# A change to a kernel

A Trainium2 kernel in raw Bass. Each change is traced through the code before it is run; then its result is given, and at the end why.

## The inputs

From the reference program:

~~~python
kernel_name = 'mk_seq_preln_d4_jaxref_r8_bd7ac8'
~~~

The reference program's inputs, by name, type and shape:

~~~text
L0_attn_hidden_states: float32 [8, 512, 128]
L0_attn_q_proj_w: float32 [128, 128]
L0_attn_k_proj_w: float32 [128, 128]
L0_attn_v_proj_w: float32 [128, 128]
L0_attn_b_proj_w: float32 [4, 128]
L0_attn_q_conv_w: float32 [128, 4]
L0_attn_k_conv_w: float32 [128, 4]
L0_attn_v_conv_w: float32 [128, 4]
L0_attn_fir_short_w: float32 [4, 32, 5]
L0_attn_fir_long_w: float32 [4, 32, 64]
L0_attn_fuse_w1: float32 [128, 144]
L0_attn_fuse_b1: float32 [128]
L0_attn_fuse_w2: float32 [4, 128]
L0_attn_fuse_b2: float32 [4]
L0_attn_logit_temp: float32 [1]
L0_attn_res_scale_short: float32 [1]
L0_attn_res_scale_long: float32 [1]
L0_attn_o_norm_w: float32 [32]
L0_attn_o_proj_w: float32 [128, 128]
L0_ffn_Wr: float32 [128, 8]
L0_ffn_br: float32 [8]
L0_ffn_W1: float32 [8, 128, 512]
L0_ffn_W2: float32 [8, 512, 128]
L1_attn_Wq: float32 [4, 128, 128]
L1_attn_Wk: float32 [4, 128, 128]
L1_attn_Wv: float32 [4, 128, 128]
L1_attn_Wo: float32 [4, 128, 128]
L1_attn_bo: float32 [4, 128]
L1_attn_ln1_g: float32 [4, 128]
L1_attn_ln1_b: float32 [4, 128]
L1_attn_W1: float32 [4, 128, 512]
L1_attn_b1: float32 [4, 512]
L1_attn_W2: float32 [4, 512, 128]
L1_attn_b2: float32 [4, 128]
L1_attn_ln2_g: float32 [4, 128]
L1_attn_ln2_b: float32 [4, 128]
L1_ffn_gate_w: float32 [8, 128]
L1_ffn_ln_gamma: float32 [128]
L1_ffn_ln_beta: float32 [128]
L1_ffn_fc1s: float32 [8, 512, 128]
L1_ffn_b1s: float32 [8, 512]
L1_ffn_fc2s: float32 [8, 128, 512]
L1_ffn_b2s: float32 [8, 128]
L2_attn_ln1_g: float32 [128]
L2_attn_ln1_b: float32 [128]
L2_attn_ln2_g: float32 [128]
L2_attn_ln2_b: float32 [128]
L2_attn_rms_in_w: float32 [128]
L2_attn_Wq: float32 [128, 128]
L2_attn_Wk: float32 [128, 128]
L2_attn_Wv: float32 [128, 256]
L2_attn_conv_q_w: float32 [128, 4]
L2_attn_conv_k_w: float32 [128, 4]
L2_attn_conv_v_w: float32 [256, 4]
L2_attn_Wa: float32 [128, 4]
L2_attn_dt_bias: float32 [4]
L2_attn_A_log: float32 [4]
L2_attn_Wb: float32 [128, 4]
L2_attn_Wg: float32 [128, 256]
L2_attn_o_norm_w: float32 [64]
L2_attn_Wo: float32 [256, 128]
L2_attn_W2: float32 [128, 128]
L2_attn_b2: float32 [128]
L2_ffn_wqkv: float32 [2, 128, 1536]
L2_ffn_q_scale: float32 [2, 64]
L2_ffn_k_scale: float32 [2, 64]
L2_ffn_wo: float32 [2, 512, 128]
L2_ffn_ln_g: float32 [2, 128]
L2_ffn_ln_b: float32 [2, 128]
L2_ffn_w1: float32 [2, 128, 682]
L2_ffn_b1: float32 [2, 682]
L2_ffn_w2: float32 [2, 341, 128]
L2_ffn_b2: float32 [2, 128]
L3_attn_W_write: float32 [128, 128]
L3_attn_W_read: float32 [128, 128]
L3_attn_decay: float32 []
L3_attn_log_alpha: float32 []
L3_ffn_Wgate: float32 [128, 8]
L3_ffn_bgate: float32 [8]
L3_ffn_W1: float32 [8, 128, 256]
L3_ffn_b1: float32 [8, 256]
L3_ffn_W2: float32 [8, 128, 256]
L3_ffn_b2: float32 [8, 256]
L3_ffn_Wg: float32 [8, 256, 256]
L3_ffn_bg: float32 [8, 256]
L3_ffn_Wl: float32 [8, 256, 256]
L3_ffn_bl: float32 [8, 256]
L3_ffn_W3: float32 [8, 256, 128]
L3_ffn_b3: float32 [8, 128]
~~~

## The kernel

This version passes the check below. Parts that the changes do not touch are left out, as marked.

~~~python
from contextlib import ExitStack
import numpy as np
import concourse.bass as bass
from concourse import mybir
F32, BF16 = mybir.dt.float32, mybir.dt.bfloat16
ALU = mybir.AluOpType
ACT = mybir.ActivationFunctionType
AX = mybir.AxisListType.X
P = 128
BATCH, SEQ, DIM = 8, 512, 128
TILES = SEQ // P
BANK = 512
# ... lines 13 to 30 left out
    def at(self, name):
        if self.strict:
            return self.steps.sem, self.steps.marks[self.unit, name]
        return self.steps.sem, 1
# ... lines 35 to 45 left out
    def wait_ge(self, sem, value):
        if self.passed.get(sem.name, 0) < value:
            self.passed[sem.name] = value
            if self.real is not None:
                self.real.wait_ge(sem, value)
# ... lines 51 to 92 left out
    def __init__(self, run, stage, b, before=None):
        self.b, self.lane, self.stage, self.before, self.after, self.previous = b, b % LANES, stage, before, None, None
        if before:
            before.after = self
        self.banks = run.banks[self.lane * LANE_BANKS:(self.lane + 1) * LANE_BANKS]
# ... lines 98 to 103 left out
        self.strict, self.banks, self.c = on, banks, None
# ... lines 105 to 122 left out
        for engine in (self.pe, self.act, self.dve, self.pool):
            self.meet(engine)
    def weights_landed(self, name):
        for engine in (self.pe, self.act, self.dve, self.pool):
# ... lines 127 to 152 left out
def in_two_lanes(stage, run, units, lead=1):
# ... lines 154 to 157 left out
class Arena:
    def __init__(self, pieces):
        self.pieces = [list(p) for p in pieces]
    def take(self, *shape):
        n = int(np.prod(shape))
# ... lines 163 to 165 left out
        tensor, at = piece[0], piece[1]
        piece[1], piece[2] = at + n, piece[2] - n
        v = tensor[:, at:at + n]
        if len(shape) > 1:
            names = "abcd"[:len(shape)]
            v = v.rearrange(f"p ({' '.join(names)}) -> p {' '.join(names)}", **{x: s for x, s in zip(names, shape)})
        return v
def pack(parts):
    where, cols, at = {}, [], 0
    for name, a in parts:
        a = np.asarray(a, np.float32)
        full = np.zeros((P, a.shape[1]), np.float32)
        full[:a.shape[0]] = a
        cols.append(full)
        where[name] = (at, a.shape[0], a.shape[1])
        at += a.shape[1]
    return np.ascontiguousarray(np.concatenate(cols, axis=1)), where
class Weights:
    def __init__(self, tensor, where, at=0):
        self.tensor, self.where, self.at = tensor, where, at
    def __call__(self, name, rows=None, cols=None):
        at, r, c = self.where[name]
# ... lines 188 to 190 left out
def constants():
    i = np.arange(P)
    parts = [("ident", np.eye(P)), ("neghalf", np.full((P, 64), -0.5)), ("ones", np.ones((P, P))),
# ... lines 194 to 208 left out
    parts += [("lag", np.maximum(i[None, :] - 1 - i[:, None], 0)), ("place", np.broadcast_to(i[None, :], (P, P))),
# ... lines 210 to 225 left out
def over(view, n):
    m = view.shape[1]
    return view.unsqueeze(2).broadcast_to([view.shape[0], m, n])
def per_tile(view, tiles):
    return view.unsqueeze(1).broadcast_to([view.shape[0], tiles, view.shape[1]])
# ... lines 231 to 233 left out
    return bank[:, :].rearrange("p (t d) -> p t d", d=P)
def cols_of(t):
    return slice(t * P, (t + 1) * P)
MASKS = [("ident", P), ("first", 4 * P), ("later", 4 * P), ("turned", 3 * P), ("band", 192)]
class Masks:
    def __init__(self, tensor):
        self.tensor, self.where, at = tensor, {}, 0
        for name, n in MASKS:
            self.where[name] = (at, at + n)
            at += n
    def __call__(self, name):
        lo, hi = self.where[name]
        return self.tensor[:, lo:hi]
    def start_dve(self, dve, u, c):
        blocks = lambda name: self(name).rearrange("p (b n) -> p b n", n=P)
        dve.tensor_copy(self("ident"), c("ident")).then_inc(*u.dve.step())
        dve.tensor_copy(self("band"), c("band")).then_inc(*u.dve.step())
        for name in ("first", "later", "turned"):
            dve.memset(self(name), 0.0).then_inc(*u.dve.step())
        dve.wait_ge(*u.dve.last())
        dve.memset(blocks("first")[:, 0, :], -1e30).then_inc(*u.dve.step())
        for name in ("first", "later"):
            dve.tensor_copy(blocks(name)[:, 1::2, :], per_tile(c("causal"), 2)).then_inc(*u.dve.step())
        dve.tensor_copy(blocks("turned")[:, 0::2, :], per_tile(c("causal_turned"), 2)).then_inc(*u.dve.step())
def norm_stats(dve, u, src, n, eps, name):
    tiles = src.shape[1]
    for t in range(tiles):
        dve.bn_stats(n.stats[:, t, :], src[:, t, :]).then_inc(*u.dve.step())
    dve.wait_ge(*u.dve.last())
    for t in range(tiles):
        dve.bn_aggr(n.mv[:, t, :], n.stats[:, t, :]).then_inc(*u.dve.step())
    dve.wait_ge(*u.dve.last())
    dve.tensor_scalar(n.rstd, n.mv[:, :, 1], eps, None, ALU.add).then_inc(*u.dve.step(name))
def norm_root(pool, u, c, n, shifted, name):
    pool.wait_ge(*u.dve.at(shifted))
    pool.tensor_tensor(n.rstd, n.rstd, c("neghalf", cols=(0, n.rstd.shape[1])), ALU.pow).then_inc(*u.pool.step(name))
def norm_rows(dve, u, src, dst, n, root, name):
    dve.wait_ge(*u.pool.at(root))
    for t in range(src.shape[1]):
        dve.tensor_scalar(dst[:, t, :], src[:, t, :], n.mv[:, t, 0:1], n.rstd[:, t:t + 1], ALU.subtract,
                          ALU.mult).then_inc(*u.dve.step(name))
class Norm:
    def __init__(self, arena):
        self.stats, self.mv, self.rstd = arena.take(TILES, 6), arena.take(TILES, 2), arena.take(TILES)
def turn(pe, u, c, bank, blocks, name, rows=P):
# ... lines 279 to 284 stand in the diff
    return [v[:, first + t * P:first + (t + 1) * P] for t in range(TILES)]
def log1p_rest(dve, u, e, one_more, rest, name):
    dve.tensor_scalar(one_more, e, 1.0, None, ALU.add).then_inc(*u.dve.step())
    dve.wait_ge(*u.dve.last())
    dve.tensor_scalar(rest, one_more, -1.0, None, ALU.add).then_inc(*u.dve.step())
    dve.wait_ge(*u.dve.last())
    dve.tensor_tensor(rest, e, rest, ALU.subtract).then_inc(*u.dve.step(name))
def ranks(dve, u, eq, pre, n):
    a, b = pre
    dve.memset(a[:, :, 0:1], 0.0).then_inc(*u.dve.step())
    dve.tensor_copy(a[:, :, 1:n], eq[:, :, 0:n - 1]).then_inc(*u.dve.step())
    step = 1
    while step < n:
        dve.wait_ge(*u.dve.last())
        dve.tensor_copy(b[:, :, 0:step], a[:, :, 0:step]).then_inc(*u.dve.step())
        dve.tensor_tensor(b[:, :, step:n], a[:, :, step:n], a[:, :, 0:n - step], ALU.add).then_inc(*u.dve.step())
        a, b = b, a
        step *= 2
    dve.wait_ge(*u.dve.last())
    return a
CHUNK = 2 * P
HALF = BATCH * TILES // 2
REGION = BATCH * SEQ
ROOM = EXPERTS * REGION + (EXPERTS - 1) * CHUNK
ROW = P + 4
SHARE, PLACE = P, P + 1
NOWHERE = CHUNK
MOST_CHUNKS = REGION // CHUNK
ROW_BUFFERS, EXPERT_BUFFERS = 4, 3
BLANK_ROWS = 18
def chunks_of(picks):
    return BATCH * SEQ * picks // CHUNK + EXPERTS - 1
def layout_sort(picks):
    e, wide = np.arange(EXPERTS), lambda v: np.broadcast_to(np.reshape(v, (1, -1)), (P, np.size(v)))
    places = np.arange(BATCH * TILES)[None, :] * P + np.arange(P)[:, None]
    return [("regions", wide(e * REGION)), ("chunk_starts", wide(np.arange(MOST_CHUNKS) * CHUNK)),
            ("up_to", wide(e[None, :] <= e[:, None])), ("chunks", wide(np.arange(chunks_of(picks)))), ("places", places)]
def in_halves(entry, route, run, batches, halves):
    for n, half in enumerate(halves):
        in_two_lanes(entry, run, batches[n * len(batches) // 2:(n + 1) * len(batches) // 2])
        route.pe(run.pe, half)
        route.act(run.act, half)
        route.dve(run.dve, half)
        route.pool(run.pool, half)
class Blank:
    def __init__(self, run, w, arena):
        self.run, self.w, self.rows = run, w, arena.take(BLANK_ROWS, ROW)
# ... lines 332 to 339 left out
        for at in range(0, ROOM // P, BLANK_ROWS):
# ... lines 341 to 343 left out
        self.run, self.w, self.picks, self.n = run, w, picks, chunks_of(picks)
        self.room, self.experts = run.drams["room", name], run.drams["experts", name]
        self.where = run.indices[:, 0:BATCH * TILES * picks].rearrange("p (n t) -> p n t", n=picks)
        at = BATCH * TILES * picks
        self.chunk_row, self.chunk_expert = (run.indices[:, at + n * self.n:at + (n + 1) * self.n] for n in range(2))
        self.earlier, self.ones = (arena.take(P // 2).bitcast(BF16) for _ in range(2))
# ... lines 350 to 352 left out
        self.more, self.before = arena.take(EXPERTS, MOST_CHUNKS), arena.take(EXPERTS, EXPERTS)
# ... lines 354 to 460 left out
def spread_at(start, u):
    sem, value = start[u.lane]
    return sem, value + 32 * (u.b // LANES + 1)
def back_sp(sp, run, spread, Y):
    for lane in range(LANES):
        sp.wait_ge(*run.landed(f"spread{lane}"))
    rows, part, at = spread.rearrange("(t p) d -> p t d", p=P), Y.shape[1] // ROW_BUFFERS, []
    for n in range(ROW_BUFFERS):
        cols = slice(n * part, (n + 1) * part)
        sp.dma_start(Y[:, cols, :], rows[:, cols, :]).then_inc(*run.landing(f"rows{n}"))
        at.append(run.landed(f"rows{n}"))
    return at
HEADS, DK = 4, 32
SMALL, QUARTERS = 32, 4
SMALL_LEVELS = 5
INVERTED = 2 * HEADS
CHUNKS = TILES
def heads_of(v, d=DK):
    return v.rearrange("p t (h d) -> p (t h) d", d=d)
def chunk_heads(v, chunk, d=DK):
    return v[:, chunk, :].rearrange("p (h d) -> p h d", d=d)
def every_head(mask):
    return mask.unsqueeze(1).broadcast_to([P, HEADS, P])
def every_chunk(mask):
    return mask.unsqueeze(1).broadcast_to([P, 2, P])
def pair_of(bank):
    return bank[:, :].rearrange("p (c a n) -> p c a n", c=2, a=2)
def odd_blocks(v, n):
    return v.rearrange("p (b two s) -> p b two s", two=2, s=1 << n)[:, :, 1, :]
def packed(v, n):
    return v.rearrange("p (b s) -> p b s", s=1 << n)
def all_heads(v):
    return v.rearrange("p h n -> p (h n)")
def of_heads(bank, width, d):
    return bank[:, 0:width].rearrange("p (h d) -> p h d", d=d)
def quarter(i):
    return slice(i * SMALL, (i + 1) * SMALL)
def half_of(g):
    return slice(2 * g * SMALL, 2 * (g + 1) * SMALL)
def delta_phases(pair):
    names = [f"score{pair}", f"strict{pair}"]
    for n in range(1, SMALL_LEVELS + 1):
        names += [f"left{pair}_{n}", f"right{pair}_{n}"]
    names += [f"turn{pair}", f"left{pair}_6", f"right{pair}_6", f"wt{pair}"]
# ... lines 505 to 510 stand in the diff
        self.NT, self.AT, self.X, self.XT, self.T1 = (arena.take(2, HEADS, P) for _ in range(5))
        self.WT = arena.take(2, P)
        small, whole = INVERTED * SMALL, lambda v: v.rearrange("p c h n -> p (c h n)")
        blocks = lambda v, n: v.rearrange("p (m n) -> p m n", n=n)
        self.xt_columns, self.x_columns = whole(self.X)[:, 0:small], whole(self.X)[:, small:2 * small]
        self.xt, self.x = blocks(self.xt_columns, SMALL), blocks(self.x_columns, SMALL)
        self.strict = arena.take(INVERTED, 2 * SMALL)
        self.strict_half = [self.strict[:, :, n * SMALL:(n + 1) * SMALL] for n in range(2)]
        self.part = blocks(whole(self.T1)[:, 0:small], SMALL)
        self.x_half, self.part_half = (blocks(whole(v)[:, 2 * small:], 2 * SMALL) for v in (self.X, self.T1))
        self.NT8, self.XT8 = (v.rearrange("p c h n -> p (c h) n") for v in (self.NT, self.XT))
        self.U = [arena.take(HEADS, dv) for _ in range(2)]
        self.S, self.gain = arena.take(HEADS * dv), arena.take(HEADS * dv)
        self.own = c(f"blocks{dv}")
        self.qS = arena.take(HEADS, dv) if scaled else None
    def score_pe(self, pe, u, pair, kT, kbq):
        for hh in range(HEADS):
            part = slice(DK * hh, DK * hh + DK)
            for j in range(2):
                chunk = 2 * pair + j
                made = pe.matmul(u.banks[hh][:, j * 2 * P:(j + 1) * 2 * P], kT[part, chunk, :],
                                 kbq[part, chunk].rearrange("p a n -> p (a n)"))
            made.then_inc(*u.pe.step(f"score{pair}_{hh}"))
        yield f"score{pair}"
        yield f"strict{pair}"
    def start_dve(self, dve, u):
        dve.memset(self.XT, 0.0).then_inc(*u.dve.step())
        dve.memset(self.strict, 0.0).then_inc(*u.dve.step("strict_cleared"))
    def levels_pe(self, pe, u, pair, between):
        b = u.banks
        for n in range(1, SMALL_LEVELS):
            pe.wait_ge(*u.dve.at(f"x{pair}_{n - 1}"))
            if n == 1:
                pe.wait_ge(*u.act.at(f"strict{pair}"))
            for m in range(INVERTED):
                for g in map(half_of, range(2)):
# ... lines 547 to 552 stand in the diff
            for m in range(INVERTED):
                for q in map(quarter, range(QUARTERS)):
                    made = pe.matmul(packed(b[3][q, m * half:(m + 1) * half], n), self.part[q, m, :],
# ... lines 556 to 561 stand in the diff
            for i in (0, 2):
                made = pe.matmul(b[2][quarter(i + 1), m * SMALL:(m + 1) * SMALL], self.NT8[quarter(i), m, quarter(i + 1)],
# ... lines 564 to 569 stand in the diff
        for m in range(INVERTED):
            for i in (0, 2):
                made = pe.matmul(b[3][quarter(i), m * SMALL:(m + 1) * SMALL], self.part[quarter(i + 1), m, :],
# ... lines 573 to 578 stand in the diff
        for m in range(INVERTED):
            made = pe.transpose(b[0][0:half, m * half:(m + 1) * half], self.XT8[0:half, m, 0:half],
# ... lines 581 to 592 stand in the diff
        for m in range(INVERTED):
            made = pe.matmul(b[3][0:half, m * half:(m + 1) * half], self.part_half[half:P, m, :], self.XT8[half:P, m, half:P])
        made.then_inc(*u.pe.step(f"right{pair}_6"))
        next(between, None)
        yield f"right{pair}_6"
    def strict_act(self, act, u, pair):
        for i in range(QUARTERS):
            act.copy(self.strict_half[i % 2][quarter(i)], self.NT8[quarter(i), :, quarter(i)]).then_inc(*u.act.step(f"strict{pair}"))
    def levels_act(self, act, u, pair):
        b, half = u.banks, 2 * SMALL
        for n in range(1, SMALL_LEVELS):
            yield f"left{pair}_{n}"
            yield f"right{pair}_{n}"
        act.wait_ge(*u.dve.at(f"xt{pair}_{SMALL_LEVELS - 1}"))
        for i in (0, 1):
            act.copy(self.XT8[quarter(i), :, quarter(i)], self.xt[quarter(i)]).then_inc(*u.act.step())
        act.wait_ge(*u.pe.at(f"left{pair}_5"))
        act.copy(self.part[quarter(1)], of_heads(b[2], INVERTED * SMALL, SMALL)[quarter(1)]).then_inc(*u.act.step(f"part{pair}_5"))
        for i in (2, 3):
            act.copy(self.XT8[quarter(i), :, quarter(i)], self.xt[quarter(i)]).then_inc(*u.act.step())
        yield f"left{pair}_5"
        act.wait_ge(*u.pe.at(f"right{pair}_5"))
        act.mul(self.XT8[quarter(0), :, quarter(1)], of_heads(b[3], INVERTED * SMALL, SMALL)[quarter(0)], -1.0).then_inc(
            *u.act.step(f"joined{pair}"))
        yield f"right{pair}_5"
        act.wait_ge(*u.pe.at(f"turned{pair}"))
        act.copy(self.x_half[0:half], of_heads(b[0], BANK, half)[0:half]).then_inc(*u.act.step(f"x_half{pair}"))
        yield f"turn{pair}"
        act.wait_ge(*u.pe.at(f"left{pair}_6"))
        act.copy(self.part_half[half:P], of_heads(b[2], BANK, half)[half:P]).then_inc(*u.act.step(f"part_half{pair}"))
        yield f"left{pair}_6"
        yield f"right{pair}_6"
    def level0_dve(self, dve, u, pair):
        dve.wait_ge(*u.act.at(f"strict{pair}"))
        dve.tensor_tensor(self.part, *self.strict_half, ALU.add).then_inc(*u.dve.step())
        dve.wait_ge(*u.dve.last())
        dve.tensor_tensor(self.part, self.part, per_tile(self.c("small0"), INVERTED), ALU.mult).then_inc(*u.dve.step())
        dve.wait_ge(*u.dve.last())
        dve.tensor_tensor(self.xt, per_tile(self.c("small_ident"), INVERTED), self.part, ALU.subtract).then_inc(*u.dve.step())
        dve.wait_ge(*u.dve.last())
        dve.transpose(self.x_columns, self.xt_columns).then_inc(*u.dve.step(f"x{pair}_0"))
    def levels_dve(self, dve, u, pair, between):
        b, half = u.banks, 2 * SMALL
        for n in range(1, SMALL_LEVELS):
# ... lines 637 to 666 left out
        dve.tensor_scalar(self.XT8[0:half, :, half:P], of_heads(b[3], BANK, half)[0:half], -1.0, None, ALU.mult).then_inc(
# ... lines 668 to 682 left out
        bank, dv = u.banks[1], self.dv
# ... lines 684 to 700 left out
    return [("q", w["q_proj_w"].T), ("k", w["k_proj_w"].T), ("v", w["v_proj_w"].T), ("beta", w["b_proj_w"].T),
            ("q_conv", w["q_conv_w"]), ("k_conv", w["k_conv_w"]), ("v_conv", w["v_conv_w"]),
            ("short", w["fir_short_w"].reshape(P, L0_ATTN_SHORT)),
            ("fuse_hidden", w["fuse_w1"][:, :DIM].T), ("fuse_stats", stat_w.reshape(P, P)),
            ("fuse_b1", w["fuse_b1"][:, None]), ("fuse_w2", np.pad(w["fuse_w2"].T, ((0, 0), (0, DK - 4)))), ("fuse_b2", bc(w["fuse_b2"])),
            ("temp", bc(w["logit_temp"])), ("res", bc(np.concatenate([w["res_scale_short"], w["res_scale_long"]]))),
            ("o_norm", np.tile(w["o_norm_w"], HEADS)[:, None]), ("o", w["o_proj_w"].T),
            ("nowhere", BATCH * SEQ + P * np.arange(2)[None, :] + np.arange(P)[:, None])]
def bands_l0_attn(w):
    long = w["fir_long_w"].reshape(P, L0_ATTN_LONG)
    s, t = np.arange(P)[:, None], np.arange(L0_ATTN_LONG)[None, :]
    tap = s - t - 1
    inside = (tap >= 0) & (tap < L0_ATTN_LONG)
    padded = np.concatenate([long, np.zeros((P, 1), np.float32)], axis=1)
    bands = padded[:, np.where(inside, tap, L0_ATTN_LONG)]
    return np.ascontiguousarray(bands.transpose(1, 0, 2).reshape(P, P * L0_ATTN_LONG))
class L0AttnLane:
    def __init__(self, c, arena, vT, shortT, vearly, vrow):
        self.norm, self.delta = Norm(arena), Delta(c, arena, DK, False)
        self.vT, self.shortT, self.longT = vT, shortT, arena.take(SEQ)
        self.vearly, self.vrow, self.lrow = vearly, vrow, vearly
        self.before = {name: arena.take(L0_ATTN_CONV - 1 + SEQ) for name in "qkv"}
        self.stat_rows = arena.take(TILES, HEADS, 32)
        self.z, self.zT = arena.take(TILES, P), arena.take(SEQ)
        self.qrow, self.krow, self.vb, self.kb, self.drow, self.kT = (arena.take(TILES, P) for _ in range(6))
        self.kbq, self.beta = arena.take(TILES, 2, P), arena.take(TILES, HEADS)
        self.ss, self.rn = arena.take(2, L0_ATTN_GROUPS), arena.take(2, L0_ATTN_GROUPS)
        self.logits, self.most = arena.take(L0_ATTN_GROUPS, 4), arena.take(L0_ATTN_GROUPS)
        d = self.delta
        self.conv = {"v": flat(self.drow), "k": flat(self.kT), "q": flat(self.kb)}
        self.shaped = {"v": self.vT[:, L0_ATTN_PAD:], "k": self.longT, "q": self.shortT}
        self.rows = {"v": self.vrow, "k": self.krow, "q": self.qrow}
        self.squares = [flat(self.vb), flat(self.kb), all_heads(d.T1[:, 0]), all_heads(d.T1[:, 1])]
        self.hidden = [all_heads(v[:, n]) for v in (d.X, d.AT) for n in range(2)]
        self.branches = [self.qrow, self.lrow, self.drow, self.vrow]
        self.st4 = self.stat_rows.rearrange("p t h c -> p (t h) c")
        self.lengths = self.stat_rows.rearrange("p t h (n c) -> p (t h) n c", c=4)[:, :, 0:4, 3]
class L0Attn:
    def __init__(self, run, w, arena, X):
        self.run, self.c, self.w, self.X = run, run.c, w, X
        self.bands = arena.take(P, L0_ATTN_LONG)
        self.vT, self.shortT = arena.take(LANES, L0_ATTN_PAD + SEQ), arena.take(LANES, SEQ)
        self.vrows = arena.take(2, LANES, TILES * P)
        rows = [self.vrows[:, a].rearrange("p l (t n) -> p l t n", n=P) for a in range(2)]
# ... lines 745 to 750 stand in the diff
        w, low, temp_inv = self.w, self.low, self.temp_inv
        for m in self.lanes:
            for name in "qkv":
                dve.memset(m.before[name][:, 0:L0_ATTN_CONV - 1], 0.0).then_inc(*u.dve.step())
            dve.memset(m.vT[:, 0:L0_ATTN_PAD], 0.0).then_inc(*u.dve.step())
            dve.memset(m.stat_rows, 0.0).then_inc(*u.dve.step())
            m.delta.start_dve(dve, u)
        dve.tensor_scalar(low, w("temp"), -1.0, None, ALU.mult).then_inc(*u.dve.step())
        dve.wait_ge(*u.dve.last())
        dve.tensor_tensor(low, low, w("temp"), ALU.min).then_inc(*u.dve.step("low"))
        dve.wait_ge(*u.act.at("temp_exp"))
        log1p_rest(dve, u, low, self.one_more, self.rest, "temp_rest")
        dve.wait_ge(*u.act.at("temp_log"))
        dve.tensor_tensor(temp_inv, temp_inv, self.rest, ALU.add).then_inc(*u.dve.step())
        dve.tensor_scalar(low, w("temp"), 0.0, 1e-4, ALU.max, ALU.add).then_inc(*u.dve.step())
        dve.wait_ge(*u.dve.last())
        dve.tensor_tensor(temp_inv, temp_inv, low, ALU.add).then_inc(*u.dve.step())
        dve.wait_ge(*u.dve.last())
        dve.reciprocal(temp_inv, temp_inv).then_inc(*u.dve.step())
    def start_act(self, act, u):
        act.wait_ge(*u.dve.at("low"))
        act.activation(self.low, self.low, ACT.Exp).then_inc(*u.act.step("temp_exp"))
# ... lines 773 to 779 stand in the diff
        turn(pe, u, c, b[0], tiles_of(m.z), "z_turned")
        yield "features"
        pe.wait_ge(*u.act.at("zT"))
        for n, name in enumerate("vkq"):
            pe.matmul(b[1 + n][:, :], w(name), m.zT).then_inc(*u.pe.step(name))
        for t in range(TILES):
            made = pe.matmul(b[0][:, t * HEADS:(t + 1) * HEADS], m.zT[:, cols_of(t)], w("beta"))
        made.then_inc(*u.pe.step("beta"))
        yield "project"
        yield "convolve"
        for n, name in enumerate("vkq"):
            pe.wait_ge(*u.act.at(f"{name}_shaped"))
            turn(pe, u, c, b[1 + n], columns_of(m.shaped[name]), f"{name}_rows")
        turn(pe, u, c, b[0], [m.vT[:, t * P:(t + 1) * P] for t in range(TILES)], "v_early")
        yield "rows"
# ... lines 795 to 800 stand in the diff
        turn(pe, u, c, b[1], tiles_of(m.kb), "kbT")
        turn(pe, u, c, b[2], tiles_of(m.qrow), "qT")
        yield "keys"
        if u.lane == 0:
            self.products = self.products_pe(pe, u)
        products = self.products
        for pair in range(CHUNKS // 2):
            if pair == 0:
                pe.wait_ge(*u.act.at("keyed"))
                pe.wait_ge(*u.act.at("held"))
            else:
                pe.wait_ge(*u.act.at("got1"))
                pe.wait_ge(*u.dve.at("state1"))
            yield from d.score_pe(pe, u, pair, m.kT, m.kbq)
            yield from d.levels_pe(pe, u, pair, products)
            yield from d.wt_pe(pe, u, pair, m.kb)
            for j in range(2):
                chunk = 2 * pair + j
                pe.wait_ge(*u.act.at(f"wt_moved{pair}"))
                if chunk > 0:
                    pe.wait_ge(*u.dve.at(f"state{chunk - 1}"))
                    pe.wait_ge(*u.act.at(f"got{chunk - 1}"))
                else:
                    pe.wait_ge(*u.dve.at("cleared"))
# ... lines 825 to 830 stand in the diff
                for hh in range(HEADS):
# ... lines 832 to 837 stand in the diff
        yield "branches"
        yield "squares"
        pe.wait_ge(*u.act.at("lengths"))
        pe.wait_ge(*u.act.at(f"got{CHUNKS - 1}"))
        turn(pe, u, c, b[2], [m.stat_rows[:, t].rearrange("p h c -> p (h c)") for t in range(TILES)], "statT")
        yield "statistics"
        pe.wait_ge(*u.act.at("statT"))
        for hh in range(HEADS):
            part = (DK * hh, DK * hh + DK)
            pe.matmul(b[hh][:, :], w("fuse_stats", rows=part), m.shortT[part[0]:part[1], :]).then_inc(*u.pe.step(f"gate{hh}"))
        yield "gate"
        for hh in range(HEADS):
            pe.wait_ge(*u.act.at(f"hidden{hh}"))
            made = pe.matmul(b[0][DK * hh:DK * hh + DK, :], w("fuse_w2"), m.hidden[hh])
        made.then_inc(*u.pe.step("logit_rows"))
        yield "hidden"
        pe.wait_ge(*u.act.at("logit_rows"))
        turn(pe, u, c, b[1], columns_of(m.shortT), "logits")
        yield "logits"
        yield "softmax"
        yield "mix"
        pe.wait_ge(*u.dve.at("normed"))
        turn(pe, u, c, b[0], tiles_of(m.qrow), "oT")
        yield "out"
        pe.wait_ge(*u.act.at("oT"))
        for t in range(TILES):
            made = pe.matmul(b[1][:, cols_of(t)], m.longT[:, cols_of(t)], w("o"))
        made.then_inc(*u.pe.step("projected"))
        yield "end"
    def act(self, act, u):
        m, b, w = self.lanes[u.lane], u.banks, self.w
        d = m.delta
        yield "stats"
        act.wait_ge(*u.pe.at("z_turned"))
        act.copy(m.zT, b[0][:, :]).then_inc(*u.act.step("zT"))
        yield "features"
        for n, name in enumerate("vkq"):
            act.wait_ge(*u.pe.at(name))
            act.copy(m.before[name][:, L0_ATTN_CONV - 1:], b[1 + n][:, :]).then_inc(*u.act.step(f"{name}_moved"))
        act.wait_ge(*u.pe.at("beta"))
        act.activation(m.beta, b[0][:, 0:L0_ATTN_GROUPS].rearrange("p (t h) -> p t h", h=HEADS), ACT.Sigmoid).then_inc(
            *u.act.step("beta"))
        yield "project"
        for name in "vkq":
# ... lines 882 to 959 left out
        for at in range(0, P, L0_ATTN_GROUP):
# ... lines 961 to 982 left out
        for _ in range(L0_ATTN_WAIT):
            yield
        for lane, one in enumerate((u, second)):
# ... lines 986 to 993 left out
    def dve(self, dve, u):
        m, b, w, c, x = self.lanes[u.lane], u.banks, self.w, self.c, self.X[:, u.rows, :]
        d = m.delta
# ... lines 997 to 1047 left out
        for _ in filters:
# ... lines 1049 to 1186 left out
        self.run, self.c, self.w, self.X, self.rows, self.logits = run, run.c, w, X, rows, logits
        self.lanes = [EntryLane(arena) for _ in range(LANES)]
# ... lines 1189 to 1248 left out
        logits, at = self.logits[:, u.half, :], self.sort.where[:, 0, u.half]
# ... lines 1250 to 1268 left out
        self.run, self.c, self.sort = run, run.c, sort
        self.lanes = [ChunkLane(run, arena, lane, L0_FFN_FF) for lane in range(LANES)]
# ... lines 1271 to 1344 left out
    for n, at in enumerate(back_sp(run.sp, run, run.drams["spread"], Y)):
# ... lines 1346 to 1415 left out
class L1Attn:
    def __init__(self, run, w, X, Y, lanes, enter):
        self.c, self.masks, self.weights, self.X, self.Y, self.lanes, self.enter = run.c, run.masks, w, X, Y, lanes, enter
# ... lines 1419 to 1429 left out
    def pe(self, pe, u):
# ... lines 1431 to 1439 left out
        for pair, bank in enumerate((b[3], b[0])):
# ... lines 1441 to 1445 left out
        for r in range(2):
# ... lines 1447 to 1455 left out
            for j in range(2):
                made = pe.transpose(b[0][:, cols_of(j)], m.top[r][:, j].rearrange("p h d -> p (h d)"), c("ident"))
# ... lines 1458 to 1464 left out
            if r == 0:
                self.contexts_pe(pe, u, b[1])
                pe.wait_ge(*u.dve.at("queries"))
                for t in range(TILES):
                    made = pe.transpose(b[2][0:L1_ATTN_HALF, cols_of(t)], m.qg[:, t, :], c("ident"))
# ... lines 1470 to 1479 left out
        for t in range(TILES):
            made = pe.transpose(b[0][:, cols_of(t)], m.qm[:, cols_of(t)], c("ident"))
# ... lines 1482 to 1504 left out
    def scores_pe(self, pe, u, r):
        m, b = self.lanes[u.lane], u.banks
        for hh in range(L1_ATTN_LOCAL):
            pe.matmul(b[hh][:, :], self.masks("ident"), self.masks("later" if r else "first"), start=True, stop=False)
# ... lines 1509 to 1514 left out
    def turned_scores_pe(self, pe, u, r):
        m, b = self.lanes[u.lane], u.banks
        first, second = 2 * r, 2 * r + 1
        for hh in range(L1_ATTN_LOCAL):
            pe.matmul(b[hh][:, 0:3 * P], self.masks("ident"), self.masks("turned"), start=True, stop=False)
# ... lines 1520 to 1569 left out
        for pair, bank in enumerate((b[3], b[0])):
# ... lines 1571 to 1615 left out
        for pair, bank in enumerate((b[3], b[0])):
# ... lines 1617 to 1737 left out
    lanes = [L1AttnLane(arena) for _ in range(LANES)]
# ... lines 1739 to 1769 left out
        self.run, self.c, self.w, self.X, self.rows, self.scores = run, run.c, w, X, rows, scores
        self.lanes = [L1EntryLane(arena) for _ in range(LANES)]
# ... lines 1772 to 1829 left out
        run, by_row = self.run, lambda dram: dram.rearrange("(t p) c -> p t c", p=P)
# ... lines 1831 to 1838 left out
        self.c, self.w, self.scores, self.banks = run.c, w, scores, run.banks
# ... lines 1840 to 1843 left out
        self.earlier, self.ones = (arena.take(P // 2).bitcast(BF16) for _ in range(2))
# ... lines 1845 to 1925 left out
        self.run, self.choice, self.whole, self.lists, self.chunks = run, choice, whole, lists, None
# ... lines 1927 to 1980 left out
        self.run, self.c, self.w, self.lists, self.chunks = run, run.c, w, lists, chunks
        self.lanes = [L1ChunkLane(arena) for _ in range(LANES)]
# ... lines 1983 to 2065 left out
    run.pool.wait_ge(*run.landed("l1_rows"))
    run.pool.wait_ge(*run.landed("l1_kept"))
    for e in range(LANES):
        for k in range(2):
            lists.hot_dve(run.dve, e, k)
            lists.list_pe(run.pe, e, k)
        lists.index_dve(run.dve, e)
        lists.fetch_pool(run.pool, e)
    in_two_lanes(chunks, run, tiles)
    run.sp.wait_ge(*run.landed("l1_kept"))
    back_sp(run.sp, run, run.drams["spread"], X)
L2_ATTN_CONV, L2_ATTN_DV = 4, 64
L2_ATTN_VAL = HEADS * L2_ATTN_DV
L2_ATTN_GROUPS = TILES * HEADS
def layout_l2_attn(w):
    bc = lambda v: np.broadcast_to(np.reshape(v, (1, -1)), (P, np.size(v)))
    parts = [("q", w["Wq"]), ("k", w["Wk"]), ("v", w["Wv"]), ("ab", np.concatenate([w["Wa"], w["Wb"]], axis=1)),
             ("gate", w["Wg"]), ("q_conv", w["conv_q_w"]), ("k_conv", w["conv_k_w"]),
             ("v_conv0", w["conv_v_w"][:P]), ("v_conv1", w["conv_v_w"][P:]), ("o0", w["Wo"][:P]), ("o1", w["Wo"][P:]),
             ("w2", w["W2"]), ("b2", bc(w["b2"])), ("ln1_g", bc(w["ln1_g"])), ("ln1_b", bc(w["ln1_b"])),
             ("dt", bc(w["dt_bias"])), ("A", bc(w["A_log"])), ("o_norm", np.tile(w["o_norm_w"], 2)[:, None])]
    return parts + [(c, w[c][:, None]) for c in ("rms_in_w", "ln2_g", "ln2_b")]
L2_ATTN_CONVS = [("q", 0, "q_conv"), ("k", 0, "k_conv"), ("v", 0, "v_conv0"), ("v", 1, "v_conv1")]
class L2AttnLane:
    def __init__(self, c, arena):
        self.norm, self.delta = Norm(arena), Delta(c, arena, L2_ATTN_DV, True)
        self.before = [arena.take(L2_ATTN_CONV - 1 + SEQ) for _ in range(2)]
        self.z, self.a, self.hT = arena.take(TILES, P), arena.take(TILES, P), arena.take(SEQ)
        self.qrow, self.krow, self.kb, self.kT = (arena.take(TILES, P) for _ in range(4))
        self.vrow, self.gates, self.orow = (arena.take(TILES, L2_ATTN_VAL) for _ in range(3))
        self.kbq = arena.take(TILES, 2, P)
        self.gt, self.gtm = arena.take(2, HEADS, P), arena.take(2, HEADS, P)
        self.conv = [all_heads(v) for v in (self.gt[:, 0], self.gt[:, 1], self.gtm[:, 0], self.gtm[:, 1])]
        self.steps = [self.a, self.delta.T1[:, 0]]
        self.beta, self.g, self.log = (arena.take(TILES, HEADS) for _ in range(3))
        self.low, self.one_more, self.rest = (arena.take(TILES, HEADS) for _ in range(3))
        self.dec = arena.take(2 * L2_ATTN_GROUPS + TILES)
        self.from_start, self.to_end = self.dec[:, 0:L2_ATTN_GROUPS], self.dec[:, L2_ATTN_GROUPS:2 * L2_ATTN_GROUPS]
        self.whole = self.dec[:, 2 * L2_ATTN_GROUPS:]
        self.ss, self.rn = arena.take(2, L2_ATTN_GROUPS), arena.take(2, L2_ATTN_GROUPS)
        self.wide = self.orow[:, 0:2, :].rearrange("p a b -> p (a b)")
        self.gflat, self.by_beta = self.g.rearrange("p t h -> p (t h)"), self.beta.rearrange("p t h -> p (t h)")
class L2Attn:
    def __init__(self, run, w, arena, X):
# ... lines 2110 to 2115 stand in the diff
        for m in self.lanes:
            m.delta.start_dve(dve, u)
            for before in m.before:
                dve.memset(before[:, 0:L2_ATTN_CONV - 1], 0.0).then_inc(*u.dve.step())
# ... lines 2120 to 2126 stand in the diff
        yield "affine"
        pe.wait_ge(*u.dve.at("scaled"))
        turn(pe, u, c, b[0], tiles_of(m.a), "a_turned")
        yield "features"
        pe.wait_ge(*u.act.at("hT"))
        for t in range(TILES):
            made = pe.matmul(b[3][:, t * 8:(t + 1) * 8], m.hT[:, cols_of(t)], w("ab"))
        made.then_inc(*u.pe.step("ab"))
        for n in range(3):
            name, half, _ = L2_ATTN_CONVS[n]
            pe.matmul(b[n][:, :], w(name, cols=(half * P, half * P + P)), m.hT).then_inc(*u.pe.step(f"project{n}"))
        yield "project"
        pe.wait_ge(*u.act.at("beta"))
        pe.wait_ge(*u.dve.at("biased"))
        pe.matmul(b[3][:, :], w("v", cols=(P, 2 * P)), m.hT).then_inc(*u.pe.step("project3"))
        for n in range(2):
            pe.wait_ge(*u.act.at(f"moved{n}"))
            for j in range(2):
                made = pe.matmul(b[n][:, j * L2_ATTN_VAL:(j + 1) * L2_ATTN_VAL], m.hT[:, cols_of(2 * n + j)], w("gate"))
            made.then_inc(*u.pe.step(f"gate{n}"))
        yield "convolve"
        pe.wait_ge(*u.act.at("moved2"))
        pe.wait_ge(*u.dve.at("wide"))
        pe.matmul(b[2][:, 0:L2_ATTN_GROUPS], c("tri_incl"), m.gflat)
        pe.matmul(b[2][:, L2_ATTN_GROUPS:2 * L2_ATTN_GROUPS], c("after"), m.gflat)
        for t in range(TILES):
            at = 2 * L2_ATTN_GROUPS + t
            made = pe.matmul(b[2][:, at:at + 1], m.wide[:, cols_of(t)], c("ones", cols=(0, 1)))
        made.then_inc(*u.pe.step("decays"))
        yield "decays"
        pe.wait_ge(*u.act.at("gate1"))
        pe.wait_ge(*u.act.at("decays"))
        for n in (0, 1, 2, 3):
            conv = (n + 2) % 4
# ... lines 2161 to 2166 stand in the diff
        turn(pe, u, c, b[2], tiles_of(m.qrow), "qT")
        yield "keys"
        pe.wait_ge(*u.act.at("keyed"))
        for pair in range(CHUNKS // 2):
            if pair > 0:
                pe.wait_ge(*u.dve.at("got1"))
            for j in range(2):
                pe.wait_ge(*u.dve.at(f"steps{pair}_{j}"))
                pe.matmul(b[2 + j][:, :], c("after"), flat(m.steps[j])).then_inc(*u.pe.step(f"between{pair}_{j}"))
            yield f"between{pair}"
            pe.wait_ge(*u.act.at(f"between{pair}_1"))
            yield from d.score_pe(pe, u, pair, m.kT, m.kbq)
            yield from d.levels_pe(pe, u, pair, iter(()))
            yield from d.wt_pe(pe, u, pair, m.kb)
            for j in range(2):
                chunk = 2 * pair + j
                pe.wait_ge(*u.act.at(f"wt_moved{pair}"))
                if chunk > 0:
                    pe.wait_ge(*u.dve.at(f"state{chunk - 1}"))
                else:
# ... lines 2187 to 2192 stand in the diff
                if j > 0:
                    pe.wait_ge(*u.dve.at(f"got{chunk - 1}"))
# ... lines 2195 to 2200 stand in the diff
        for n in range(2):
            turn(pe, u, c, b[n], [m.orow[:, t, n * P:(n + 1) * P] for t in range(TILES)], f"oT{n}")
        yield "out rows"
        pe.wait_ge(*u.act.at("oT1"))
        for t in range(TILES):
            for n in range(2):
                made = pe.matmul(b[2][:, cols_of(t)], m.conv[n][:, cols_of(t)], w(f"o{n}"), start=n == 0, stop=n == 1)
        made.then_inc(*u.pe.step("projected"))
        yield "out"
        pe.wait_ge(*u.dve.at("a2"))
        turn(pe, u, c, b[3], tiles_of(m.a), "a2_turned")
        yield "norm"
        pe.wait_ge(*u.act.at("hT2"))
        for t in range(TILES):
            made = pe.matmul(b[0][:, cols_of(t)], m.hT[:, cols_of(t)], w("w2"))
        made.then_inc(*u.pe.step("forward"))
        yield "end"
    def act(self, act, u):
        m, b, w = self.lanes[u.lane], u.banks, self.w
        d = m.delta
        yield "stats"
        yield "again"
        act.wait_ge(*u.dve.at("affine"))
        act.activation(m.kb, m.a, ACT.Square).then_inc(*u.act.step("a_squares"))
        yield "affine"
        act.wait_ge(*u.pe.at("a_turned"))
        act.activation(m.hT, b[0][:, :], ACT.Identity, scale=w("rms_in_w")).then_inc(*u.act.step("hT"))
        yield "features"
        act.wait_ge(*u.pe.at("ab"))
        ab = b[3][:, 0:TILES * 8].rearrange("p (t c) -> p t c", c=8)
        act.activation(m.beta, ab[:, :, HEADS:8], ACT.Sigmoid).then_inc(*u.act.step("beta"))
        for n in range(2):
            act.wait_ge(*u.pe.at(f"project{n}"))
            act.copy(m.before[n][:, L2_ATTN_CONV - 1:], b[n][:, :]).then_inc(*u.act.step(f"moved{n}"))
        act.wait_ge(*u.dve.at("low"))
        act.activation(m.low, m.low, ACT.Exp).then_inc(*u.act.step("rate_exp"))
        yield "project"
        act.wait_ge(*u.dve.at("rate_rest"))
        act.activation(m.log, m.one_more, ACT.Ln).then_inc(*u.act.step("rate_log"))
        for n in (2, 3):
            act.wait_ge(*u.pe.at(f"project{n}"))
            act.wait_ge(*u.dve.at(f"convolved{n - 2}"))
            act.copy(m.before[n - 2][:, L2_ATTN_CONV - 1:], b[n][:, :]).then_inc(*u.act.step(f"moved{n}"))
        for n in range(2):
# ... lines 2245 to 2314 left out
    def dve(self, dve, u):
        m, b, w, c, x = self.lanes[u.lane], u.banks, self.w, self.c, self.X[:, u.rows, :]
        d = m.delta
# ... lines 2318 to 2486 left out
def layout_l2_ffn(w):
    parts = []
    for n in range(L2_FFN_DEPTH):
        bc = lambda v: np.broadcast_to(v[None, :], (P, v.shape[0]))
# ... lines 2491 to 2502 left out
def every_head64(v):
    return v.unsqueeze(1).broadcast_to([P, L2_FFN_HEADS, v.shape[1]])
# ... lines 2505 to 2521 left out
class L2Ffn:
    def __init__(self, run, w, arena, X, Y, lanes, enter):
        self.c, self.masks, self.weights, self.X, self.Y, self.lanes, self.enter = run.c, run.masks, w, X, Y, lanes, enter
# ... lines 2525 to 2551 left out
    def pe(self, pe, u):
# ... lines 2553 to 2558 left out
        for t in range(TILES):
# ... lines 2560 to 2567 left out
            for n, bank in enumerate((b[3], b[2])):
                pe.wait_ge(*u.dve.at(f"rotated{t}_{n}"))
                pe.wait_ge(*u.act.at(f"v{t}"))
                for j in range(L2_FFN_PAIRS):
                    made = pe.transpose(bank[:, cols_of(j)], m.cos[:, n, cols_of(j)], c("ident"))
# ... lines 2573 to 2620 left out
    def scores_pe(self, pe, u, t, group):
        m = self.lanes[u.lane]
        at, lo = self.keys_of(t)
        both = [bank[:, 0:2 * (L2_FFN_SPAN - lo)].rearrange("p (j c) -> p j c", j=2) for bank in u.banks[0:2]]
        for side in range(2):
            pe.matmul(both[side], self.masks("ident"), per_tile(self.masks("band")[:, lo:L2_FFN_SPAN], 2), start=True, stop=False)
# ... lines 2627 to 2631 left out
    def turn_pe(self, pe, u, t, group, n):
# ... lines 2633 to 2638 left out
        for side in ((0, 1) if t else (1,)):
            for hh in range(4):
                made = pe.transpose(u.banks[2 + side][:, cols_of(hh)], m.probs[n % 2][:, hh, side * P:(side + 1) * P],
                                    self.c("ident"))
# ... lines 2643 to 2838 left out
    lanes = [L2FfnLane(arena) for _ in range(LANES)]
# ... lines 2840 to 2856 left out
class L3Attn:
    def __init__(self, run, w, arena, X):
        self.run, self.c, self.w, self.X = run, run.c, w, X
        self.e, self.one_more, self.rest, self.lg, self.chunk_decay, self.alpha = (arena.take(1) for _ in range(6))
        self.decay_to, self.from_start, self.to_end, self.read = arena.take(P), arena.take(P), arena.take(1), arena.take(P)
        self.lanes = [L3AttnLane(arena) for _ in range(LANES)]
    def powers_act(self, act, u):
# ... lines 2864 to 2870 left out
        act.activation(self.from_start, c("place"), ACT.Exp, scale=lg).then_inc(*u.act.step())
# ... lines 2872 to 2979 left out
def experts_l3_ffn(w):
    out = np.zeros((EXPERTS, P, L3_FFN_COLUMNS), np.float32)
    def put(name, a):
        at, n = L3_FFN_PARTS[name]
        out[:, 0:a.shape[1], at:at + n] = a
# ... lines 2985 to 3000 left out
        self.high, self.both = arena.take(HALF), arena.take(HALF)
# ... lines 3002 to 3070 left out
        self.run, self.c, self.sort = run, run.c, sort
        self.lanes = [L3ChunkLane(run, arena, lane) for lane in range(LANES)]
# ... lines 3073 to 3077 left out
        at, n = L3_FFN_PARTS[name]
# ... lines 3079 to 3091 left out
        for name, bank in (("two", b[2]), ("one", b[1])):
# ... lines 3093 to 3097 left out
        for name, bank in (("gate", b[0]), ("lin", b[1])):
# ... lines 3099 to 3191 left out
def program(run, mem, x, consts, packs, places):
    widths = [a.shape[1] for a in packs]
# ... lines 3194 to 3198 left out
    run.masks.start_dve(run.dve, Unit(run, "masks", 0), run.c)
    for n, (_, _, stage) in enumerate(STAGES):
# ... lines 3201 to 3207 left out
        spare = [(side, used, side.shape[1] - used) for side, used in
# ... lines 3209 to 3211 left out
def build(nc, x, consts, consts_at, packs, places, drams):
    ctx = ExitStack()
    with ctx:
        def sbuf(name, columns):
            return ctx.enter_context(nc.sbuf_tensor(name, [P, columns], F32))
        psum = [ctx.enter_context(nc.psum_tensor(f"banks_lane{lane}", [P, LANE_BANKS * BANK], F32)) for lane in range(LANES)]
        banks = [psum[b // LANE_BANKS][:, (b % LANE_BANKS) * BANK:(b % LANE_BANKS + 1) * BANK] for b in range(8)]
# ... lines 3219 to 3225 left out
        C = sbuf("constants", consts.shape[1])
        wide = [max([a.shape[1] for a in packs[n::2]], default=1) for n in range(2)]
        sides = [sbuf(f"weights_{n}", wide[n]) for n in range(2)]
        work_columns = SBUF_COLUMNS - X.shape[1] * DIM - consts.shape[1] - sum(wide) - sum(n for _, n in MASKS) // 2
# ... lines 3230 to 3233 left out
        masks = ctx.enter_context(nc.sbuf_tensor("masks", [P, sum(n for _, n in MASKS)], mybir.dt.bfloat16))
        marks = {}
        for engines in (None, nc):
            run = Run(engines, sems, marks, banks)
            run.c, run.psum, run.masks = Weights(C, consts_at), psum, Masks(masks)
            run.drams, run.indices, run.chunk_places = drams, indices, chunk_places
            program(run, mem, x, consts, packs, places)
def kernel(**inputs):
# ... lines 3242 to 3244 left out
    for prefix, layout, _ in STAGES:
        own = {k[len(prefix):]: np.asarray(v) for k, v in inputs.items() if k.startswith(prefix)}
        a, at = pack(layout(own))
# ... lines 3248 to 3259 left out
    dram = {k: nc.dram_tensor(k, list(a.shape), F32, kind="ExternalInput").ap() for k, a in arrays.items()}
# ... lines 3261 to 3271 left out
~~~

## The check

Each version is built for the chip and then run in the instruction-level simulator with its race detector on. The run must end, and the outputs must be finite and agree with the reference within bounds. A version can fail by a data race, a semaphore race, a deadlock, NaN or inf, wrong values, a read of memory that it has not written, or a refusal by the build. The simulator fills memory that was never written with NaN and refuses most reads of bytes that still belong to an earlier tile.

## Change 1, to the kernel above

~~~diff
--- before.py
+++ after.py
@@ -279,6 +279,9 @@
     for t, block in enumerate(blocks):
         done = pe.transpose(bank[0:rows, t * P:(t + 1) * P], block, c("ident"))
     done.then_inc(*u.pe.step(name))
+def keep_busy(pe, masks, place, n):
+    for _ in range(n):
+        pe.matmul(place, masks("ident"), masks("later")[:, 0:place.shape[1]], start=True, stop=True)
 def tiles_of(v):
     return [v[:, t, :] for t in range(TILES)]
 def columns_of(v, first=0):
@@ -505,6 +508,7 @@
     for chunk in (2 * pair, 2 * pair + 1):
         names += [f"u{chunk}", f"out{chunk}"]
     return names
+FILL_SMALL, FILL_JOIN, FILL_VALUES, FILL_ENTRY = 3, 4, 3, 8
 class Delta:
     def __init__(self, c, arena, dv, scaled):
         self.c, self.dv, self.width = c, dv, HEADS * dv
@@ -547,6 +551,7 @@
                     made = pe.matmul(b[2][g, m * SMALL:(m + 1) * SMALL], self.strict[g, m, :], self.x[g, m, :])
             made.then_inc(*u.pe.step(f"left{pair}_{n}"))
             next(between, None)
+            keep_busy(pe, self.masks, b[3][:, BANK // 2:], FILL_SMALL)
             yield f"left{pair}_{n}"
             pe.wait_ge(*u.dve.at(f"part{pair}_{n}"))
             half = SMALL // 2
@@ -556,6 +561,7 @@
                                      odd_blocks(self.xt[q, m, :], n))
             made.then_inc(*u.pe.step(f"right{pair}_{n}"))
             next(between, None)
+            keep_busy(pe, self.masks, b[3][:, BANK // 2:], FILL_SMALL)
             yield f"right{pair}_{n}"
         pe.wait_ge(*u.dve.at(f"x{pair}_{SMALL_LEVELS - 1}"))
         for m in range(INVERTED):
@@ -564,6 +570,7 @@
                                  self.x[quarter(i), m, :])
         made.then_inc(*u.pe.step(f"left{pair}_5"))
         next(between, None)
+        keep_busy(pe, self.masks, b[3][:, BANK // 2:], FILL_JOIN)
         yield f"left{pair}_5"
         pe.wait_ge(*u.act.at(f"part{pair}_5"))
         pe.wait_ge(*u.dve.at(f"part{pair}_5"))
@@ -573,6 +580,7 @@
                                  self.xt[quarter(i + 1), m, :])
         made.then_inc(*u.pe.step(f"right{pair}_5"))
         next(between, None)
+        keep_busy(pe, self.masks, b[3][:, BANK // 2:], FILL_JOIN)
         yield f"right{pair}_5"
         half = 2 * SMALL
         pe.wait_ge(*u.act.at(f"joined{pair}"))
@@ -581,12 +589,14 @@
                                 self.c("ident", rows=(0, half), cols=(0, half)))
         made.then_inc(*u.pe.step(f"turned{pair}"))
         next(between, None)
+        keep_busy(pe, self.masks, b[3][:, BANK // 2:], FILL_JOIN)
         yield f"turn{pair}"
         pe.wait_ge(*u.act.at(f"x_half{pair}"))
         for m in range(INVERTED):
             made = pe.matmul(b[2][half:P, m * half:(m + 1) * half], self.NT8[0:half, m, half:P], self.x_half[0:half, m, :])
         made.then_inc(*u.pe.step(f"left{pair}_6"))
         next(between, None)
+        keep_busy(pe, self.masks, b[3][:, BANK // 2:], FILL_JOIN)
         yield f"left{pair}_6"
         pe.wait_ge(*u.act.at(f"part_half{pair}"))
         pe.wait_ge(*u.dve.at(f"joined{pair}"))
@@ -745,6 +755,8 @@
         self.lrows = rows[0]
         self.lanes = [L0AttnLane(run.c, arena, self.vT[:, lane, :], self.shortT[:, lane, :], rows[0][:, lane], rows[1][:, lane])
                       for lane in range(LANES)]
+        for m in self.lanes:
+            m.delta.masks = run.masks
         self.units, self.filters, self.products = units_of(run, ["l0_attn"]), None, None
         self.low, self.one_more, self.rest, self.temp_inv = (arena.take(1) for _ in range(4))
     def start_dve(self, dve, u):
@@ -773,7 +785,7 @@
         act.wait_ge(*u.dve.at("temp_rest"))
         act.activation(self.temp_inv, self.one_more, ACT.Ln).then_inc(*u.act.step("temp_log"))
     def pe(self, pe, u):
-        m, b, w, c = self.lanes[u.lane], u.banks, self.w, self.c
+        m, b, w, c, run_masks = self.lanes[u.lane], u.banks, self.w, self.c, self.run.masks
         d = m.delta
         yield "stats"
         pe.wait_ge(*u.dve.at("rows"))
@@ -795,6 +807,7 @@
         pe.wait_ge(*u.act.at("v_early"))
         pe.wait_ge(*u.act.at("q_rows"))
         pe.matmul(b[3][:, :], w("fuse_hidden"), m.zT).then_inc(*u.pe.step("held"))
+        keep_busy(pe, run_masks, b[0][:, :], FILL_ENTRY)
         pe.wait_ge(*u.dve.at("ready"))
         pe.wait_ge(*u.act.at("beta"))
         turn(pe, u, c, b[0], tiles_of(m.krow), "kT")
@@ -825,6 +838,7 @@
                     pe.wait_ge(*self.first(u).dve.at("filtered"))
                 d.values_pe(pe, u, j, chunk_heads(m.vb, chunk)).then_inc(*u.pe.step(f"u{chunk}"))
                 pe.matmul(b[2][:, 0:P], m.kbq[:, chunk, 1, :], d.S, start=True, stop=False)
+                keep_busy(pe, run_masks, b[0][:, BANK // 2:], FILL_VALUES)
                 yield f"u{chunk}"
                 pe.wait_ge(*u.act.at(f"values{chunk}"))
                 pe.matmul(b[3][:, 0:P], m.krow[:, chunk, :], all_heads(d.U[j])).then_inc(*u.pe.step(f"added{chunk}"))
@@ -832,6 +846,7 @@
                     made = pe.matmul(b[2][:, hh * DK:(hh + 1) * DK], d.AT[:, j, hh, :], d.U[j][:, hh, :], start=False,
                                      stop=hh == HEADS - 1)
                 made.then_inc(*u.pe.step(f"out{chunk}"))
+                keep_busy(pe, run_masks, b[0][:, BANK // 2:], FILL_VALUES)
                 yield f"out{chunk}"
         pe.wait_ge(*u.dve.at(f"state{CHUNKS - 1}"))
         turn(pe, u, c, b[0], columns_of(m.shortT), "short_rows")
@@ -2110,6 +2125,8 @@
         self.run, self.c, self.w, self.X = run, run.c, w, X
         self.rate = arena.take(HEADS)
         self.lanes = [L2AttnLane(run.c, arena) for _ in range(LANES)]
+        for m in self.lanes:
+            m.delta.masks = run.masks
     def start_act(self, act, u):
         act.activation(self.rate, self.w("A"), ACT.Exp).then_inc(*u.act.step("rate"))
     def start_dve(self, dve, u):
@@ -2120,7 +2137,7 @@
         dve.wait_ge(*u.act.at("rate"))
         dve.tensor_scalar(self.rate, self.rate, -1.0, None, ALU.mult).then_inc(*u.dve.step())
     def pe(self, pe, u):
-        m, b, w, c = self.lanes[u.lane], u.banks, self.w, self.c
+        m, b, w, c, run_masks = self.lanes[u.lane], u.banks, self.w, self.c, self.run.masks
         d = m.delta
         yield "stats"
         yield "again"
@@ -2161,6 +2178,8 @@
             pe.wait_ge(*u.act.at(f"shaped{conv}"))
             turn(pe, u, c, b[n], columns_of(m.conv[conv]), f"rows{conv}")
         yield "rows"
+        pe.wait_ge(*u.act.at("v_rows0"))
+        keep_busy(pe, run_masks, b[0][:, :], FILL_ENTRY)
         pe.wait_ge(*u.dve.at("ready"))
         turn(pe, u, c, b[0], tiles_of(m.krow), "kT")
         turn(pe, u, c, b[1], tiles_of(m.kb), "kbT")
@@ -2187,6 +2206,7 @@
                     pe.wait_ge(*u.dve.at("cleared"))
                 d.values_pe(pe, u, j, chunk_heads(m.vrow, chunk, L2_ATTN_DV)).then_inc(*u.pe.step(f"u{chunk}"))
                 pe.matmul(b[2][:, 0:d.width], m.kbq[:, chunk, 1, :], d.S).then_inc(*u.pe.step(f"carried{chunk}"))
+                keep_busy(pe, run_masks, b[1][:, BANK // 2:], FILL_VALUES)
                 yield f"u{chunk}"
                 pe.wait_ge(*u.act.at(f"values{chunk}"))
                 pe.matmul(b[3][:, 0:d.width], m.krow[:, chunk, :], all_heads(d.U[j])).then_inc(*u.pe.step(f"added{chunk}"))
@@ -2195,6 +2215,7 @@
                 for hh in range(HEADS):
                     made = pe.matmul(b[0][:, hh * d.dv:(hh + 1) * d.dv], d.AT[:, j, hh, :], d.U[j][:, hh, :])
                 made.then_inc(*u.pe.step(f"out{chunk}"))
+                keep_busy(pe, run_masks, b[1][:, BANK // 2:], FILL_VALUES)
                 yield f"out{chunk}"
         yield "squares"
         pe.wait_ge(*u.dve.at("normed"))
~~~

### Trace

1. The diff in order.
- `keep_busy`: n bf16 matmuls, `ident` stationary and `later` moving, `start=True, stop=True`, no increment.
- `FILL_*`: 3, 4, 3, 8.
- `levels_pe`: fills on `b[3][:, 256:512]` after each `left`/`right` 1 to 4, and after `left_5`, `right_5`, `turned`, `left_6`.
- `L0Attn.__init__`: `m.delta.masks`.
- `L0Attn.pe`: `run_masks`; 8 fills on all of `b[0]` after `held`; 3 fills on `b[0][:, 256:512]` after the carry matmul and after `out`.
- `L2Attn`: the same `delta.masks`; a wait on `v_rows0` and 8 fills on `b[0]`; 3 fills on `b[1][:, 256:512]` after `carried` and after `out`.

2. Operands. `("ident", P), ("first", 4 * P), ("later", 4 * P)` gives `ident` 128 columns and `later` 512. `place.shape[1]` is 512 or 256, so `masks("later")[:, 0:512]` is in range. Both operands are bf16 in SBUF; the output is fp32 in PSUM, at most one bank. `banks[b]` is a 512-column slice, so `BANK // 2:` gives 256 columns. The operands are legal.

3. Names. `d.masks` is set in both constructors before `levels_pe` runs. `run.masks` is set before `program`. `self.run` exists in both classes. These close.

4. Who writes the masks before the new L0 reads? `run.masks.start_dve(run.dve, Unit(run, "masks", 0), run.c)` runs before the stage loop. The last three writes are copies with `u.dve.step()` and no later DVE wait in that function. PE first reads them after waits on `dve.at("rows")` and on several ACT steps. Whether the masks unit's semaphore is met by PE first cannot be told from the printed lines: lines 3201 to 3207 and `meet` are left out. This stays unproved either way.

5. Does `start=True` in a fill spoil an open accumulation? In L0 the open group is `pe.matmul(b[2][:, 0:P], ..., start=True, stop=False)`, continued by `start=False` matmuls into `b[2]`. The fill between them goes to `b[0]`. The Trainium skill's PSUM page limits the clearing of a first matmul to the bank that holds its output and the quadrants it writes. Bank 2 keeps its bits. In `levels_pe` the printed products in bank 3 are complete before each fill. This closes.

6. Do the fills overwrite live bytes in `levels_pe`? Right products for n = 1 to 4 use `half = 16`, m = 0 to 7: columns 0 to 127 of bank 3. `right_5` uses m * 32: columns 0 to 255. Fills start at 256. `right_6` uses all 512 columns of `b[3]`, but it is issued after the `left_6` fill on the same engine, and no fill follows it. TensorE matmuls complete in program order. The product bytes are disjoint.

7. What of the score bytes? `score_pe` puts head 3 in `u.banks[3]`, j = 1 in columns 256 to 511, both halves of `kbq`. The fill after `left_1` overwrites these. PE has waited for `x{pair}_0` and `strict{pair}`; the code that empties the scores is left out, so whether the second half was taken by then cannot be told here. Old `left_1` already overwrites columns 0 to 255 of bank 2, which shows some ordering for head 2 only.

8. Bank sharing in time. After `right{pair}_5`:
`made.then_inc(*u.pe.step(f"right{pair}_5"))`
`keep_busy(pe, self.masks, b[3][:, BANK // 2:], FILL_JOIN)`.
ACT does `act.wait_ge(*u.pe.at(f"right{pair}_5"))` and then `act.mul(self.XT8[quarter(0), :, quarter(1)], of_heads(b[3], ...)[quarter(0)], -1.0)`. The increment comes before the four fills, so the ACT read of bank 3, partitions 0 to 31, columns 0 to 255, may run while TensorE writes bank 3, partitions 0 to 127, columns 256 to 511. Is anything between them? PE waits on `joined{pair}` only after the yield, which is after the fills. Nothing orders this pair.

9. Does the disjointness of step 6 excuse it? The PSUM page states that a TensorE write and a ScalarE or VectorE access to one bank and quadrant collide at disjoint columns too, and that the hardware does not arbitrate. The fill covers all four quadrants, so quadrant 0 is shared. The suspicion holds: this is a bank conflict.

10. Frequency. Four 256-column fills at 2.4 GHz take roughly 0.43 µs, and longer with a cold clock. ACT starts its read once its wait is met, in the same period; other work on ACT, such as the other lane's, may delay it. A conflict is possible on an ordinary schedule and is missing any order in all of them. It recurs for both pairs and each batch. For n = 1 to 4 the DVE readers of `b[3]` stand in left-out lines; the printed ACT read already suffices.

11. The other level fills. After `left_5` ACT reads `b[2]` while fills write `b[3]`: separate banks. After `turned` ACT reads `b[0]`, and after `left_6` it reads `b[2]`: separate. The `joined` waits place the `right_5` readers ahead of later fills only for ACT; the DVE side is left out.

12. L0 entry. PE waits for `v_early`, the reader name for bank 0's last `turn`, then `q_rows`, then writes `held` to `b[3]` and the fills to `b[0]`. `kT` then overwrites `b[0]` on the same engine. The L0 value fills use `b[0]`, whose last printed reader, `x_half`, was waited for in `levels_pe`. `values_pe` seems to use `u.banks[1]`. No fault is printed there.

13. L2 entry. For n = 0, conv = 2, so bank 0 holds v rows half 0; `v_rows0` fits that reader, though its step is left out. The value fills go to `b[1][:, 256:512]` straight after the `u{chunk}` increment and `carried`. The lines with `bank, dv = u.banks[1], self.dv` point to bank 1 for the values, width 4 * 64 = 256, so ACT's `values{chunk}` read probably meets the same kind of conflict. Its read is left out; step 8 does not need it.

14. Deadlock. The fills neither wait nor increment, so they add no cycle. The one new wait, `v_rows0`, names an ACT step whose producer is left out; `ready` and `kT` on bank 0 come after it. No cycle is seen.

15. Weighing. Values are not altered by disjoint, finite mask products, including -1e30 nowhere in `later` as written. The first fault met is in L0's levels: unordered TensorE writes into bank 3 beside readers of that bank, certain to be unordered and likely to overlap. The masks' order in step 4 and the score bytes in step 7 are further possible races. The forecast is a data race of the bank-conflict kind. The remaining doubt is whether the check compares banks or only bytes, and whether the accesses meet in its timing.

Verdict before the run: it fails with a data race (chance of passing: 33 in 100).

### Result

The version failed with a data race.

~~~text
PsumBankConflict: PSUM bank conflict (core 0): DVE READ(banks_lane0) and the earlier PE WRITE(banks_lane0) both use PSUM bank 3, partitions 0-31, and nothing orders them: the earlier instruction is PE instruction #178 and engine DVE is only synchronized with PE instructions through #169.
Prior Instruction I-362 :  PE Matmult out=[dt.float32@banks_lane0_set+1792:[[2048, 128], [1, 256]]] in=[dt.bfloat16@masks_set+640:[[1728, 128], [1, 256]], dt.bfloat16@masks_set:[[1728, 128], [1, 128]]] start_tensor_calc=True stop_tensor_calc=True tile_size=(128, 128) tile_position=(0, 0) 
Current Instruction I-8460 : DVE TensorTensor wait:S[done_PE_lane0]>=20 out=[dt.float32@weights_0_set+5954:[[8224, 128], [4, 64], [1, 2]]] in=[dt.float32@weights_0_set+5954:[[8224, 128], [4, 64], [1, 2]], dt.float32@banks_lane0_set+1536:[[2048, 128], [1, 128]]] op=AluOpType.subtract  update:S[done_DVE_lane0]++1
~~~

## Trying a fix

Steps 8 to 10 found this fault: fill I-362, PE #178, writes bank 3 from 1792; DVE I-8460 reads 1536 onward after `right{pair}_1`, synchronized only through #169. Each fill needs a bank whose readers PE has awaited; the `turned`, `left_6` and L2 `carried` fills likely slip alike.

~~~diff
--- before.py
+++ after.py
@@ -562,5 +562,5 @@
             made.then_inc(*u.pe.step(f"right{pair}_{n}"))
             next(between, None)
-            keep_busy(pe, self.masks, b[3][:, BANK // 2:], FILL_SMALL)
+            keep_busy(pe, self.masks, b[2][:, BANK // 2:], FILL_SMALL)
             yield f"right{pair}_{n}"
         pe.wait_ge(*u.dve.at(f"x{pair}_{SMALL_LEVELS - 1}"))
@@ -581,5 +581,5 @@
         made.then_inc(*u.pe.step(f"right{pair}_5"))
         next(between, None)
-        keep_busy(pe, self.masks, b[3][:, BANK // 2:], FILL_JOIN)
+        keep_busy(pe, self.masks, b[2][:, BANK // 2:], FILL_JOIN)
         yield f"right{pair}_5"
         half = 2 * SMALL
@@ -590,5 +590,5 @@
         made.then_inc(*u.pe.step(f"turned{pair}"))
         next(between, None)
-        keep_busy(pe, self.masks, b[3][:, BANK // 2:], FILL_JOIN)
+        keep_busy(pe, self.masks, b[2][:, BANK // 2:], FILL_JOIN)
         yield f"turn{pair}"
         pe.wait_ge(*u.act.at(f"x_half{pair}"))
@@ -597,5 +597,5 @@
         made.then_inc(*u.pe.step(f"left{pair}_6"))
         next(between, None)
-        keep_busy(pe, self.masks, b[3][:, BANK // 2:], FILL_JOIN)
+        keep_busy(pe, self.masks, b[0][:, BANK // 2:], FILL_JOIN)
         yield f"left{pair}_6"
         pe.wait_ge(*u.act.at(f"part_half{pair}"))
@@ -2207,5 +2207,5 @@
                 d.values_pe(pe, u, j, chunk_heads(m.vrow, chunk, L2_ATTN_DV)).then_inc(*u.pe.step(f"u{chunk}"))
                 pe.matmul(b[2][:, 0:d.width], m.kbq[:, chunk, 1, :], d.S).then_inc(*u.pe.step(f"carried{chunk}"))
-                keep_busy(pe, run_masks, b[1][:, BANK // 2:], FILL_VALUES)
+                keep_busy(pe, run_masks, b[3][:, BANK // 2:], FILL_VALUES)
                 yield f"u{chunk}"
                 pe.wait_ge(*u.act.at(f"values{chunk}"))
~~~

After `right` and `turned`, bank 2's `part` readers were awaited; after `left_6`, so was bank 0's `x_half`. Before L2's `added`, bank 3's readers likely precede `state` or `wt_moved`. No count or space changes. The remaining risks are left-out readers: head 3 scores beside the `left_1` fill, the `v_rows0` producer, the product banks and L2's second value fill in bank 1. These leave moderate doubt, since one unseen reader suffices for a conflict. Chance of passing: 77 in 100.

The patched version passed the check.

The pass bears the cause out for the simulator's check; the patched version was not run on a chip. The patch cures the fault: all fills stay, the overlap is kept and no wait is added. The `turned`, `left_6` and `carried` hunks guess at left-out readers, and no run tested them alone. Incrementing on the last fill instead would also order the reported read, but would hold the readers back until the fills end.

## Why change 1 failed

The rule that decides the case is in the message and on the Trainium skill's PSUM page: a PE write and a DVE or ACT access to one bank and quadrant need an order, even at disjoint columns.

Before the change, the printed lines had PE write bank 3 again only after a later wait.

A chip's result would be at risk where the two accesses meet: the page reports a hardware error and mostly wrong data for colliding reads.

The trace in hindsight. Steps 8 and 9 decided it. They used ACT's read after `right_5`; the message reports DVE's read of a small level, which step 10 mentioned but could not trace because those lines are left out.

The result settles step 15's doubt whether the check compares banks: it does. In the patched version no race showed at the places that steps 4 and 7 left open, though the lines that would explain the order are left out. Step 15's "-1e30 nowhere in `later`" was a guess and is wrong: `later` takes copies of `c("causal")`, whose left-out contents include -1e30. Step 13's second fault also rests on a left-out read and was not run alone; the patched version takes the fill after `carried` out of bank 1. Step 12's reader named `v_early` is likewise a guess, since its lines are left out.

To carry over. When filler matmuls are added after a matmul that carries the increment, check that their PSUM bank, or at least their quadrants of it, differ from those that another engine may read or write in the meantime, or that something orders the fills and those accesses. Disjoint columns of the same bank and quadrant do not protect the access.
